# A change to a kernel

A Trainium2 kernel in raw Bass. Each change is traced through the code before it is run; then its result is given, and at the end why.

## The inputs

The reference program's inputs, by name, type and shape:

~~~text
x: float32 [4, 1024, 256]
ctx_1024: float32 [4, 64, 256]
mask_BxS2_bf0: bool [4, 64]
L0_attn_scaling: float32 [64]
L0_attn_qkv_w: float32 [1536, 256]
L0_attn_qkv_b: float32 [1536]
L0_attn_o_w: float32 [256, 1024]
L0_attn_o_b: float32 [256]
L0_xattn_Wq: float32 [256, 256]
L0_xattn_bq: float32 [256]
L0_xattn_Wkv: float32 [256, 512]
L0_xattn_bkv: float32 [512]
L0_xattn_Wout: float32 [256, 256]
L0_xattn_bout: float32 [256]
L0_ffn_signatures_raw: float32 [64, 256]
L0_ffn_knot_values: float32 [8]
L0_ffn_temperature: float32 [1]
L0_ffn_compress_w1: float32 [256, 64]
L0_ffn_compress_b1: float32 [64]
L0_ffn_compress_w2: float32 [64, 2]
L0_ffn_compress_b2: float32 [2]
L0_ffn_spline_w1: float32 [64, 2, 16]
L0_ffn_spline_b1: float32 [64, 16]
L0_ffn_spline_w2: float32 [64, 16, 1]
L0_ffn_spline_b2: float32 [64, 1]
L0_ffn_directions: float32 [64, 256]
L0_ffn_norm_gamma: float32 [256]
L0_ffn_norm_beta: float32 [256]
L0_ffn_output_scale: float32 [1]
~~~

## The kernel

This version passes the check below. Parts that the changes do not touch are left out, as marked.

~~~python
from contextlib import ExitStack
import concourse.bass as bass
import numpy as np
from concourse import mybir
F32 = mybir.dt.float32
F32R = mybir.dt.float32r
U8 = mybir.dt.uint8
ALU = mybir.AluOpType
ACT = mybir.ActivationFunctionType
AX = mybir.AxisListType
P = 128
B, SEQ, D = 4, 1024, 256
H, HD, KV = 16, 64, 4
CH = 512
# ... lines 15 to 17 left out
KC = D // P
KT = SEQ // P
PAIRS = H // 2
UNITS = CHUNKS * PAIRS
SC = 64
XH = 16
XHD = D // XH
HB = P // XHD
CL, TPC = 8, 8
TILES = CL * TPC
GRID, COMP, KNOTS = 16, 64, 8
# ... lines 29 to 31 left out
EARLY_R, EARLY, LATE, ALONE = "early float32r", "early", "late", "alone"
# ... lines 33 to 58 left out
TABLE_PARTS = {"sw1": (0, 2 * GRID), "sb1": (2 * GRID, GRID), "sw2": (3 * GRID, GRID), "sb2": (4 * GRID, 1),
               "directions": (SMALL, D)}
Q_AHEAD, MAX_AHEAD, SHIFT_AHEAD, PV_BEHIND, FINISH_BEHIND = 14, 11, 2, 2, 4
# ... lines 62 to 69 left out
    t, p = divmod(u, PAIRS)
    return t, p, t // PER_BATCH, p // 2
NT_TIMES = "tiles"
SIGNALS = {
# ... lines 74 to 82 stand in the diff
    "max_d": {"max_d": 2, "relu": 1}, "max_s": {"max_s": 2, "row_max": 2},
    "max_T": {"max_T": 1}, "max_rows": {"max_row": 1},
    "scores": {"key_scores": 2, "exp": 1}, "attend": {"attended": 2}, "raw_out": {"raw_out": 1},
    "add": {"prob_sum0": 1, "prob_sum1": 1},
    "sums": {"sums": 1}, "inv": {"ln_sum": 1, "inv_sum": 1}, "heads": {"heads_out": 1},
    "table_zero": {"table_zero": 1}, "bq2": {"bq2": 1}, "mask": {"mask_add": 2},
# ... lines 89 to 105 left out
BANK_FREE = {
# ... lines 107 to 114 left out
def signals_of(stage, key):
    if stage == "load":
        return {f"load_{key[0]}": 16}
    if stage == "load_x":
        return {"load_x_first" if key[0] == 1 else "load_x_in": 16}
# ... lines 120 to 126 stand in the diff
WORKSPACE = [""] * FIRST_HALF + ["_first", "_second"]
class Plan:
    def __init__(self):
        self.entries, self.seen = [], set()
        self.total, self.counts = {}, {}
        self.rings = {"max": [0], "key": [3], "misc": [2, 6, 7]}
        self.turn = {name: -1 for name in self.rings}
        self.holder, self.banks = {}, {}
    def put(self, stage, *key):
        entry = (stage, *key)
        assert entry not in self.seen, entry
        self.seen.add(entry)
        self.entries.append(entry)
        for name, times in signals_of(stage, key).items():
            start = self.total.get(name, 0)
            self.total[name] = start + times
            self.counts[(name, *entry)] = (start, start + times)
    def take(self, ring, entry, n, freed):
        banks = self.rings[ring]
        self.turn[ring] = (self.turn[ring] + 1) % len(banks)
        at = banks[self.turn[ring]]
        self.banks[(entry, n)] = at, self.holder.get(at)
        self.holder[at] = freed
    def put_in_bank(self, stage, *key):
        signal, taker, behind = BANK_FREE[stage]
        self.put(stage, *key)
        self.take("misc", (stage, *key), 0, (signal, (taker, *key), behind))
def x_prep(plan, t):
    yield LATE
    plan.put("x_stats", t)
    yield LATE
    plan.put("x_norm", t)
    yield LATE
    yield EARLY
    for c in range(KC):
        plan.put_in_bank("x_T", t, c)
        yield LATE
        plan.put("x_split", t, c)
        if c < KC - 1:
            yield EARLY
    if t >= 2 and t % PER_BATCH == 0:
        plan.put("load_x", t + 1)
def k_projection(plan, b, half, c):
    plan.put_in_bank("k_proj", b, half, c)
# ... lines 171 to 176 stand in the diff
    plan.put("k_low", b, half, c)
    plan.put("k_swap", b, half, c)
    if half and c and b < B - 1:
        plan.put("load_x", PER_BATCH * (b + 1))
def v_projection(plan, b, half, c):
    plan.put_in_bank("v_proj", b, half, c)
    yield LATE
    plan.put("v_split", b, half, c)
def q_projection(plan, u):
    plan.put_in_bank("q_proj", u)
    yield LATE
    plan.put("q_split", u)
def shift(plan, u):
    plan.put_in_bank("max_T", u)
    yield LATE
    plan.put("max_rows", u)
def finish(plan, u):
    plan.put_in_bank("sums", u)
    yield LATE
    plan.put("inv", u)
# ... lines 197 to 208 stand in the diff
    yield EARLY
    for m in range(KC):
        plan.put_in_bank("k2", m)
        yield LATE
        plan.put("k2T", m)
        yield EARLY
    for b in range(B):
        plan.put_in_bank("v2", b)
# ... lines 217 to 347 left out
class Lane:
    def __init__(self):
        self.work, self.wanted = [], {}
    def add(self, generator, phase=EARLY):
        self.work.append(generator)
        self.wanted[generator] = phase
    def go_on(self, at, phase):
        if at >= len(self.work) or self.wanted[self.work[at]] != phase:
            return False
        self.wanted[self.work[at]] = next(self.work[at], None)
        return True
    def go_on_all(self, phase):
        return any([self.go_on(at, phase) for at in range(len(self.work))])
    def tidy(self):
        self.work[:] = [g for g in self.work if self.wanted[g] is not None]
def run(generator):
# ... lines 364 to 399 stand in the diff
        at_step(start + 6 * KT, "preps", x_prep, 2 * b + 3)
        last = start + (PER_BATCH - 1) * period
        for half in range(2):
            for c in range(PER_BATCH):
                at_step(last + (4 * half + 4) * KT + 1 + 2 * c, "preps", k_projection, b + 1, half, c)
                at_step(last + (4 * half + 5) * KT + 2 + 2 * c, "preps", v_projection, b + 1, half, c)
    for t in range(CHUNKS - 1):
        at_step((t + 1) * period + FINISH_BEHIND + 1, "background", tail, t)
    return found
def attention(plan):
    units, preps, background = Lane(), Lane(), Lane()
# ... lines 411 to 416 left out
        for offset, make, phase in ((Q_AHEAD, q_projection, EARLY_R), (SHIFT_AHEAD, shift, EARLY),
                                    (-(KT - 1) - FINISH_BEHIND, finish, EARLY)):
# ... lines 419 to 421 left out
        for lane, make, args in extra.get(step, []):
# ... lines 423 to 451 left out
        for generator in lane.work:
            run(generator)
def last_tail(plan):
    plan.holder[4], plan.holder[1] = plan.holder[3], plan.holder[0]
    plan.rings["misc"] = [2, 6, 7, 3, 4, 0, 1]
    halves = [tail(plan, FIRST_HALF), tail(plan, SECOND_HALF)]
    for _ in range(HALF_AHEAD):
# ... lines 459 to 461 left out
class Workspace:
    def __init__(self, nt, first, allocate):
        self.nt, self.first = nt, first
        cols = nt * P
# ... lines 466 to 493 left out
    def wait_ge(self, semaphore, value):
        if value > self.passed.get(semaphore.name, 0):
            self.passed[semaphore.name] = value
            self.engine.wait_ge(semaphore, value)
def build(nc, ins, out):
    plan = Plan()
# ... lines 500 to 502 left out
    with ExitStack() as ctx:
        S = {name: ctx.enter_context(nc.semaphore(name)) for name in plan.total}
        def sb(name, shape, dtype=F32):
            return ctx.enter_context(nc.sbuf_tensor(name, shape, dtype))
# ... lines 507 to 513 stand in the diff
        def loaded(name):
            return after(f"load_{name}", "load", name)
        names = ["misc0", "attended", "misc1", "misc2"]
        max_scores = ctx.enter_context(nc.psum_tensor("max_scores", [P, 2, 512], F32))
        key_scores = ctx.enter_context(nc.psum_tensor("key_scores", [P, 2, 512], F32))
        banks = [max_scores[:, 0, :], max_scores[:, 1, :]] + [psum(name) for name in names]
        banks[3:3] = [key_scores[:, 0, :], key_scores[:, 1, :]]
        attended = banks[5]
        def bank(stage, *key, n=0):
            return banks[plan.banks[((stage, *key), n)][0]]
        def freed(stage, *key, n=0):
# ... lines 525 to 528 left out
            semaphore, value = after(signal, taker, *its_key)
            return semaphore, value - behind
        consts = sb("consts_sb", [P, P + 16 + HB])
# ... lines 532 to 536 left out
        def views(name, parts):
            tile, at, found = sb(name, [P, sum(n for _, n in parts)]), 0, []
# ... lines 539 to 542 left out
        columns, (q_bias, k_bias, bq2, bk2, scaling_column, cb1) = views("columns_sb", COLUMNS)
        rows_sb, (v_bias, o_bias, bout2, gamma, beta, cb2, knots, temperature, out_scale) = views("rows_sb", ROWS)
        minus_half = sb("minus_half", [P, NT])
        wq_hl = sb("wq_hl", [P, 2, KC, H * HD], F32R)
        wk_hl = sb("wk_hl", [P, 2, KC, KV * HD], F32R)
        wv_hl = sb("wv_hl", [P, 2, KC, KV * HD], F32R)
        wo = sb("wo", [P, PAIRS, D])
        x_in = sb("x_in", [P, NT, D])
        xT = [sb(f"xT{i}", [P, 2, KC, CH], F32R) for i in range(3)]
        k_max = sb("k_max", [P, 2, KV // 2, SEQ], F32R)
        k_chain = sb("k_chain", [P, 2, 2, KV // 2, SEQ], F32R)
# ... lines 554 to 565 left out
        wq2 = sb("wq2", [P, KC, D])
        wout2 = sb("wout2", [P, KC, D])
# ... lines 568 to 572 left out
        cw1 = sb("cw1_sb", [P, KC, COMP])
        cw2 = sb("cw2_sb", [COMP, 2])
# ... lines 575 to 596 left out
        staged = heads_out[:, :, :].rearrange("p a b -> p (a b)")[:, 0:KC * (H + 2 * KV) * HD]
        staged = staged.rearrange("p (c n) -> p c n", c=KC)
        setup_rows = main.b[:, 2:4, :].rearrange("p a b -> p (a b)")[:, 0:D + HD]
        bv2 = main.b[:, 2, :]
        wkv = main.a[:, :, :].rearrange("p a b -> p (a b)").rearrange("p (c n) -> p c n", c=KC)
        ctxT = main.b[:, 0:2, :]
# ... lines 603 to 606 left out
        def k_full(c):
            return x_words[:, c * CH:(c + 1) * CH]
        def k_diff(c):
# ... lines 610 to 612 left out
        def last_unit(b, half):
            return (b * PER_BATCH - 1) * PAIRS + 4 * half + 3
# ... lines 615 to 631 left out
        def _(sync):
            sp = Waits(sync)
            sources = {
# ... lines 635 to 644 left out
                "mask": (mask_words, ins["mask"].broadcast_to([P, B * SC // 4])),
                "sig": (raw_sig, ins["sigT"].rearrange("(c p) n -> p c n", p=P)),
                "cw1": (cw1[:, :, :], ins["cw1"].rearrange("(c p) n -> p c n", p=P)),
                "cw2": (cw2[:, :], ins["cw2"]),
            }
            for name, (at, n) in TABLE_PARTS.items():
                sources[name] = table[:, at:at + n], ins[name]
            def load(name):
# ... lines 653 to 659 stand in the diff
            def load_x(t):
                rows = ins["x"][t * CH:(t + 1) * CH, :].rearrange("(i p) d -> p i d", p=P)
                if t >= 2 and t % PER_BATCH == 0:
                    sp.wait_ge(*after("k_low", "k_low", t // PER_BATCH - 1, 1, 1))
                elif t >= 2:
                    sp.wait_ge(*after("x_T", "x_T", t - 1, KC - 1))
                sync.dma_start(x_of(t)[:, :, :], rows).then_inc(S["load_x_first" if t == 1 else "load_x_in"], 16)
            def residual(j):
                rows = ins["x"][rows_of(j), :].rearrange("(i p) d -> p i d", p=P)
                if j == 0:
                    sp.wait_ge(*after("v2", "v2", B - 1))
                elif j < FIRST_HALF:
                    sp.wait_ge(*after("x3", "x3", j - 1, NT // 2 - 1))
                else:
                    sp.wait_ge(*after("sums", "sums", UNITS - 1))
                    sp.wait_ge(*after("store", "store", FIRST_HALF - 1))
                sync.dma_start(spaces[j].a[:, :, :], rows).then_inc(S[f"residual{WORKSPACE[j]}"], 16)
            def store(j):
# ... lines 678 to 695 stand in the diff
            for j in (FIRST_HALF - 1, FIRST_HALF, SECOND_HALF):
                sp.wait_ge(*after(f"store{WORKSPACE[j]}", "store", j))
        @block.tensor
        def _(tensor):
# ... lines 700 to 709 left out
            def x_T(t, c):
                pe.wait_ge(*after("normed", "x_norm", t))
                pe.wait_ge(*freed("x_T", t, c))
                pe.wait_ge(*loaded("consts"))
                transposes(bank("x_T", t, c), x_of(t), NT, c).then_inc(S["x_T"])
            def k_proj(b, half, c):
# ... lines 716 to 718 left out
                pe.wait_ge(*after("xT_low", "x_split", t, KC - 1))
                pe.wait_ge(*after("weights_low", "split_k"))
                three_products(bank("k_proj", b, half, c)[:, :], lambda a, kc: wk_hl[:, a, kc, half * P:(half + 1) * P],
                               lambda a, kc: buf[:, a, kc, :]).then_inc(S["k_proj"])
            def v_proj(b, half, c):
# ... lines 724 to 726 left out
                pe.wait_ge(*after("xT_low", "x_split", t, KC - 1))
                pe.wait_ge(*after("weights_low", "split_v"))
                for i in range(NT):
                    done = three_products(
                        ps[:, i * n:(i + 1) * n], lambda a, kc, i=i: buf[:, a, kc, i * P:(i + 1) * P],
                        lambda a, kc: wv_hl[:, a, kc, half * n:(half + 1) * n])
                done.then_inc(S["v_proj"])
            def q_proj(u):
                t, p, _, _ = unit(u)
# ... lines 736 to 748 stand in the diff
                                  k_max[rows, place, g // 2, first:first + 512], start=True, stop=True).then_inc(S[signal])
            def max_d(u, i):
                pe.wait_ge(*freed("max_d", u, i))
                max_pair(u, i, 0, "max_d")
# ... lines 753 to 755 left out
            def max_T(u):
# ... lines 757 to 760 left out
                pe.wait_ge(*loaded("consts"))
                for i in range(NT):
                    done = tensor.transpose(ps[0:HD + 1, i * P:(i + 1) * P], row_max[u % 2][:, i, :], ident)
                done.then_inc(S["max_T"])
            def scores(u, kt):
                _, _, b, g = unit(u)
                half, keys = g // 2, slice(kt * P, (kt + 1) * P)
                high, low = q_high[u % 3], q_low[u % 3]
                pe.wait_ge(*freed("scores", u, kt))
                pe.wait_ge(*after("q_low", "q_split", u))
                pe.wait_ge(*after("k_swap", "k_swap", b, half, 1))
                for part, q in ((0, high), (0, low), (1, high)):
                    for head in range(2):
                        rows, place = rows_and_place(head, g)
                        last = part == 1 and kt
                        done = tensor.matmul(key_scores[:, head, :], k_chain[rows, place, part, half, keys], q[rows, :],
                                             start=kt == 0 and part == 0 and q is high, stop=bool(last), skip_group_check=True)
                        if last:
                            done.then_inc(S["key_scores"])
                if kt == 0:
                    pe.wait_ge(*after("max_row", "max_rows", u))
                    pe.wait_ge(*after("padding", "padding"))
                    for head in range(2):
                        rows = slice(head * HD, (head + 1) * HD)
                        tensor.matmul(key_scores[:, head, :], shift_ones[rows, :], shift_row[rows, :],
                                      start=False, stop=True, skip_group_check=True).then_inc(S["key_scores"])
            def attend(u, kt):
                _, _, b, g = unit(u)
                for head in range(2):
                    pe.wait_ge(*after("exp", "scores", u, kt))
                    pe.wait_ge(*after("v_all", "v_split", b, g // 2, 0))
                    pe.wait_ge(*after("v_all", "v_split", b, g // 2, 1))
                    if kt == 0:
                        pe.wait_ge(*after("raw_out", "raw_out", u - 1))
                    tensor.matmul(attended[head * HD:(head + 1) * HD, :], v_all[:, kt, g * HD:(g + 1) * HD],
                                  prob_slot(u, kt, head), start=kt == 0,
                                  stop=kt == KT - 1).then_inc(S["attended"])
            def sums(u):
# ... lines 799 to 801 left out
                for head in range(2):
                    pe.wait_ge(*after(f"prob_sum{head}", "add", u, KT - 1))
# ... lines 804 to 806 left out
            def k2(m):
                ps = bank("k2", m)
                pe.wait_ge(*freed("k2", m))
                pe.wait_ge(*loaded("wkv"))
                pe.wait_ge(*loaded("ctxT"))
# ... lines 812 to 823 left out
            def out_proj(j, i):
                t, ps = chunk_of(j), bank("out_proj", j, i)
                rows = slice((spaces[j].first + i) * P, (spaces[j].first + i + 1) * P)
# ... lines 827 to 837 left out
            def q2(j, m):
                ps, cols = bank("q2", j, m), tiles_of(j) * P
# ... lines 840 to 872 left out
            def projected2(j, pair):
                ps, cols = bank("projected2", j, pair), tiles_of(j) * P
# ... lines 875 to 893 left out
            def compress(j):
                ps, cols = bank("compress", j), tiles_of(j) * P
# ... lines 896 to 901 left out
            def comp(j):
# ... lines 903 to 905 left out
                pe.wait_ge(*loaded("cw2"))
# ... lines 907 to 918 left out
            def gathered(j, i):
                pe.wait_ge(*freed("gathered", j, i))
                pe.wait_ge(*after("pickT_done", "pickT_ev", j))
                for name in TABLE_PARTS:
                    pe.wait_ge(*loaded(name))
                tensor.matmul(bank("gathered", j, i)[:, 0:SMALL + D], spaces[j].pickT[:, i * P:(i + 1) * P],
                              table[:, :], start=True, stop=True).then_inc(S["gathered"])
            stages = {
# ... lines 927 to 937 left out
        def _(scalar):
            act = Waits(scalar)
            def exp_set():
                scalar.preload_act_table_set("natural_log_exp_and_others")
            def soft(k):
                return main.c[:, :, :].rearrange("p a b -> p (a b)")[:, k * (HD + 1):(k + 1) * (HD + 1)]
            def x_split(t, c):
# ... lines 945 to 952 stand in the diff
                scalar.activation(soft(5), soft(4), ACT.Ln).then_inc(S["softplus_ln"])
            def k_split(b, half, c):
                ps, bias = bank("k_proj", b, half, c), k_bias[:, half:half + 1]
                act.wait_ge(*after("k_proj", "k_proj", b, half, c))
                act.wait_ge(*loaded("columns"))
                if c == 0:
                    t = b * PER_BATCH
                    act.wait_ge(*after("x_T", "x_T", t + 1 if half == 0 and t else 0, KC - 1))
                    act.wait_ge(*after("k_low", "k_low", b - 1 + half, 1 - half, 1))
                    scalar.activation(k_full(c), ps[:, :], ACT.Identity, bias=bias).then_inc(S["k_full"])
                    scalar.activation(k_diff(c)[:, 0:P], ps[:, 0:P], ACT.Identity, bias=bias).then_inc(S["k_full"])
                else:
                    act.wait_ge(*after("k_low", "k_low", b, half, 0))
                    scalar.activation(k_full(c), ps[:, :], ACT.Identity, bias=bias).then_inc(S["k_full"])
                    act.wait_ge(*after("key_scores", "scores", last_unit(b, half), KT - 1))
                    scalar.activation(k_max[:, 0, half, 512:SEQ], ps[:, :], ACT.Identity, bias=bias).then_inc(S["k_full"])
            def k_high(b, half, c):
                act.wait_ge(*after("k_full", "k_split", b, half, c))
                act.wait_ge(*after("k_diff", "k_diff", b, half, c))
                act.wait_ge(*after("key_scores", "scores", last_unit(b, half), KT - 1))
                scalar.activation(k_chain[:, 0, 0, half, c * CH:(c + 1) * CH], k_diff(c), ACT.Copy).then_inc(S["k_high"])
# ... lines 974 to 980 stand in the diff
            def max_d(u, i):
                act.wait_ge(*after("max_d", "max_d", u, i))
                if i:
# ... lines 984 to 987 left out
            def max_rows(u):
                act.wait_ge(*after("max_T", "max_T", u))
                act.wait_ge(*after("key_scores", "scores", u - 1, 0))
# ... lines 991 to 993 left out
            def scores(u, kt):
                last_u, last_kt = prob_before(u, kt)
                act.wait_ge(*after("key_scores", "scores", u, kt))
# ... lines 997 to 1002 left out
            def raw_out_(u):
                act.wait_ge(*after("attended", "attend", u, KT - 1))
# ... lines 1005 to 1012 left out
            def k2T_(m):
                act.wait_ge(*after("k2", "k2", m))
                act.wait_ge(*loaded("columns"))
# ... lines 1016 to 1028 left out
            def q2_ev(j, m):
                cols = tiles_of(j) * P
# ... lines 1031 to 1040 left out
            def p2T(j, n):
                _, i = tile_of(j, n)
# ... lines 1043 to 1063 left out
            def gelu(j):
                act.wait_ge(*after("compressed", "compress", j))
                act.wait_ge(*loaded("columns"))
# ... lines 1067 to 1083 left out
            def gathered_ev(j, i):
                ps = bank("gathered", j, i)
                act.wait_ge(*after("gathered", "gathered", j, i))
                if 1 <= j < FIRST_HALF:
                    act.wait_ge(*after("spline", "spline", j - 1))
                scalar.activation(spaces[j].small[:, i, :], ps[:, 0:SMALL], ACT.Copy).then_inc(S["small"])
                act.wait_ge(*after("projected2", "projected2", j, tiles_of(j) // 2 - 1))
# ... lines 1091 to 1097 stand in the diff
            }
            exp_set()
            for stage, *key in plan.entries:
                if stage in stages:
                    stages[stage](*key)
        @block.vector
        def _(vector):
            dve = Waits(vector)
            def soft(k):
                return main.c[:, :, :].rearrange("p a b -> p (a b)")[:, k * (HD + 1):(k + 1) * (HD + 1)]
# ... lines 1108 to 1116 left out
            def normalise(space, src, dst):
                for i in range(space.nt):
                    vector.tensor_scalar(dst[:, i, :], src[:, i, :], space.moments[:, i, 0:1], space.rstd[:, 1, i:i + 1],
                                         ALU.subtract, ALU.mult).then_inc(S["normed"])
            def x_stats(t):
                dve.wait_ge(*x_loaded(t))
                dve.wait_ge(S["normed"], plan.counts.get(("normed", "x_norm", t), (0, 0))[0])
                measure(main, x_of(t), "x_stats", t)
            def x_norm(t):
                dve.wait_ge(*after("rstd", "x_stats", t))
                normalise(main, x_of(t), x_of(t))
            def x_split(t, c):
                dve.wait_ge(*after("x_T", "x_T", t, c))
                dve.wait_ge(*after("xT_high", "x_split", t, c))
# ... lines 1131 to 1152 stand in the diff
                vector.tensor_copy(scaling[:, HD:HD + 1], scaling_column).then_inc(S["softplus"])
                dve.wait_ge(S["softplus"], n + 2)
# ... lines 1155 to 1161 stand in the diff
                dve.wait_ge(S["softplus"], n + 6)
                vector.tensor_scalar(minus, u1, 1e-30, None, ALU.max).then_inc(S["softplus"])
                dve.wait_ge(S["softplus"], n + 7)
                vector.reciprocal(least, minus).then_inc(S["softplus"])
# ... lines 1166 to 1172 stand in the diff
                dve.wait_ge(S["softplus"], n + 11)
                vector.tensor_tensor(least, least, e_, ALU.mult).then_inc(S["softplus"])
                dve.wait_ge(S["softplus"], n + 12)
                vector.tensor_tensor(minus, minus, least, ALU.add).then_inc(S["softplus"])
                dve.wait_ge(S["softplus"], n + 13)
                vector.scalar_tensor_tensor(out=least, in0=scaling, scalar=0.0, in1=minus,
                                            op0=ALU.max, op1=ALU.add).then_inc(S["softplus"])
                dve.wait_ge(S["softplus"], n + 14)
# ... lines 1181 to 1191 stand in the diff
                dve.wait_ge(*loaded("rows"))
                dve.wait_ge(*after("attended", "attend", (b * PER_BATCH - 1) * PAIRS + 4 * half + 3, KT - 1))
                vector.tensor_tensor(
                    v_all[:, c * NT:(c + 1) * NT, half * n:(half + 1) * n],
                    bank("v_proj", b, half, c)[:, :].rearrange("p (i n) -> p i n", i=NT),
                    v_bias[:, half * n:(half + 1) * n].unsqueeze(1).broadcast_to([P, NT, n]),
                    ALU.add).then_inc(S["v_all"])
            def q_split(u):
                _, p, _, _ = unit(u)
                dve.wait_ge(*after("q_high", "q_split", u))
# ... lines 1202 to 1215 left out
            def add(u, kt):
                probabilities = prob_slot(u, kt, 0)
                dve.wait_ge(*after("exp", "scores", u, kt))
# ... lines 1219 to 1226 left out
            def bq2_():
                dve.wait_ge(*loaded("columns"))
                vector.tensor_scalar(bq2[:, :], bq2[:, :], XHD ** -0.5, None, ALU.mult).then_inc(S["bq2"])
            def mask():
                n = before("mask_add", "mask")
                dve.wait_ge(*loaded("mask"))
                vector.tensor_copy(mask_add[:, :], mask_u8).then_inc(S["mask_add"])
                dve.wait_ge(S["mask_add"], n + 1)
                vector.tensor_scalar(mask_add[:, :], mask_add[:, :], -3e38, 3.0, ALU.mult, ALU.mult).then_inc(S["mask_add"])
            def v2_block_(b):
# ... lines 1237 to 1240 left out
                for hh in range(2):
                    rows = slice(hh * SC, (hh + 1) * SC)
# ... lines 1243 to 1246 left out
            sig = route_w[:, :, CL:]
# ... lines 1248 to 1394 left out
            def first_max(j, which):
                nt, gate, top = tiles_of(j), spaces[j].gate, spaces[j].mag[:, :]
                src, dst = (gate[:, 6], gate[:, 7]) if which else (gate[:, 3], gate[:, 4])
# ... lines 1398 to 1423 left out
            def spline(j):
# ... lines 1425 to 1431 left out
                vector.tensor_tensor(h0, small[:, :, 0:GRID], by(0), ALU.mult).then_inc(S["spline"])
                vector.tensor_tensor(h1, small[:, :, GRID:2 * GRID], by(1), ALU.mult).then_inc(S["spline"])
# ... lines 1434 to 1438 left out
                vector.scalar_tensor_tensor(out=h1, in0=h0, scalar=0.0, in1=small[:, :, 3 * GRID:4 * GRID],
                                            op0=ALU.max, op1=ALU.mult).then_inc(S["spline"])
# ... lines 1441 to 1445 left out
                vector.tensor_scalar(mag[:, :], mag[:, :], out_scale[:, 0:1], None, ALU.mult).then_inc(S["spline"])
            def y(j):
# ... lines 1448 to 1450 left out
                for i in range(space.nt):
                    vector.scalar_tensor_tensor(
                        out=space.b[:, i, :], in0=space.directions[:, i, :], scalar=space.mag[:, i:i + 1],
                        in1=space.b[:, i, :], op0=ALU.mult, op1=ALU.add).then_inc(S["y"])
            def gamma_(j):
                space = spaces[j]
                dve.wait_ge(*after("moments", "stats", j, 3))
                for i in range(space.nt):
                    vector.scalar_tensor_tensor(
                        out=space.b[:, i, :], in0=space.b[:, i, :], scalar=space.moments[:, i, 0:1], in1=gamma[:, :],
                        op0=ALU.subtract, op1=ALU.mult).then_inc(S["gamma"])
            def beta_(j):
# ... lines 1463 to 1465 left out
                for i in range(space.nt):
                    vector.scalar_tensor_tensor(
                        out=space.b[:, i, :], in0=space.b[:, i, :], scalar=space.rstd[:, 1, i:i + 1], in1=beta[:, :],
# ... lines 1469 to 1475 stand in the diff
                "cal_b": cal_b, "cal_c": cal_c, "first_max": first_max, "pick_tiles": pick_tiles, "pick_one": pick_one,
                "spline": spline, "y": y, "gamma": gamma_, "beta": beta_,
            }
            for stage, *key in plan.entries:
                if stage in stages:
                    stages[stage](*key)
        @block.gpsimd
        def _(gpsimd):
# ... lines 1484 to 1495 left out
            def table_zero():
                gpsimd.memset(table[:, :], 0.0).then_inc(S["table_zero"])
            def rstd(space, stage, *key):
                pool.wait_ge(*after("moments", stage, *key))
                gpsimd.tensor_scalar(space.rstd[:, 0, :], space.moments[:, :, 1], EPS, None, ALU.add).then_inc(S["var_eps"])
                pool.wait_ge(*after("minus_half", "minus_half"))
                pool.wait_ge(*after("var_eps", stage, *key))
                gpsimd.tensor_tensor(space.rstd[:, 1, :], space.rstd[:, 0, :], minus_half[:, 0:space.nt],
                                     ALU.pow).then_inc(S["rstd"])
            def x_stats(t):
# ... lines 1506 to 1508 left out
            def k_diff_(b, half, c):
                base, keys, last = before("k_diff", "k_diff", b, half, c), k_full(c), CH - P
                pool.wait_ge(*after("k_full", "k_split", b, half, c))
                if c == 0:
                    gpsimd.tensor_tensor(k_diff(c)[:, P:CH], keys[:, P:CH], keys[:, 0:last], ALU.subtract).then_inc(S["k_diff"])
                else:
                    pool.wait_ge(*after("key_scores", "scores", last_unit(b, half), KT - 1))
                    gpsimd.tensor_tensor(k_max[:, 0, half, 0:512], k_full(0), keys, ALU.subtract).then_inc(S["k_diff"])
                    pool.wait_ge(S["k_diff"], base + 1)
                    gpsimd.tensor_tensor(k_diff(c)[:, 0:P], keys[:, 0:P], k_full(0)[:, last:CH], ALU.subtract).then_inc(S["k_diff"])
                    pool.wait_ge(S["k_diff"], base + 2)
                    gpsimd.tensor_tensor(k_diff(c)[:, P:CH], keys[:, P:CH], keys[:, 0:last], ALU.subtract).then_inc(S["k_diff"])
            def k_low(b, half, c):
                cols = slice(c * CH, (c + 1) * CH)
# ... lines 1523 to 1536 left out
            def heads(u):
                t, p, _, _ = unit(u)
# ... lines 1539 to 1571 left out
            stages = {
# ... lines 1573 to 1579 left out
            for stage, *key in plan.entries:
                if stage in stages:
                    pool.wait_ge(*previous)
                    make, signal = stages[stage]
                    make(*key)
                    previous = after(signal, stage, *key)
def kernel(**inputs):
# ... lines 1587 to 1590 left out
    consts = np.zeros((P, P + 16 + HB), np.float32)
# ... lines 1592 to 1626 left out
    for name, shape in INPUTS:
# ... lines 1628 to 1630 left out
        ins[name] = nc.dram_tensor(f"in_{name}", shape, mybir.dt.from_np(array.dtype), kind="ExternalInput").ap()
# ... lines 1632 to 1635 left out
~~~

## The check

Each version is built for the chip and then run in the instruction-level simulator with its race detector on. The run must end, and the outputs must be finite and agree with the reference within bounds. A version can fail by a data race, a semaphore race, a deadlock, NaN or inf, wrong values, a read of memory that it has not written, or a refusal by the build. The simulator fills memory that was never written with NaN and refuses most reads of bytes that still belong to an earlier tile.

## Change 1, to the kernel above

~~~diff
--- before.py
+++ after.py
@@ -74,9 +74,9 @@
     "ones": {"ones": 1}, "minus_half": {"minus_half": 1}, "padding": {"padding": 7},
     "x_stats": {"bn_stats": NT, "moments": NT, "var_eps": 1, "rstd": 1}, "x_norm": {"normed": NT},
     "x_T": {"x_T": 1}, "x_split": {"xT_high": 1, "xT_low": 1},
-    "split_q": {"weights_high": 1, "weights_low": 1}, "split_k": {"weights_high": 1, "weights_low": 1},
+    "scale_q": {"scaled": 1}, "split_q": {"weights_high": 1, "weights_low": 1}, "split_k": {"weights_high": 1, "weights_low": 1},
     "split_v": {"weights_high": 1, "weights_low": 1},
-    "scale_q": {"softplus": 18, "softplus_exp": 1, "softplus_ln": 1},
+    "softplus": {"softplus": 16, "softplus_exp": 1, "softplus_ln": 1},
     "k_proj": {"k_proj": 1}, "k_split": {"k_full": 2}, "k_high": {"k_high": 1}, "k_low": {"k_low": 1},
     "v_proj": {"v_proj": 1}, "v_split": {"v_all": 1},
     "q_proj": {"q_proj": 1}, "q_split": {"q_high": 1, "q_low": 1},
@@ -120,7 +120,9 @@
     if stage == "k_diff":
         return {"k_diff": 3 if key[2] else 1}
     if stage == "k_swap":
-        return {"k_swap": 16 * (4 if key[2] else 2)}
+        return {"k_swap": 16 * 2}
+    if stage == "max_swap":
+        return {"max_swap": 16 * 2}
     if stage in ("residual", "store"):
         return {f"{stage}{WORKSPACE[key[0]]}": 16}
     return {name: tiles_of(key[0]) if times == NT_TIMES else times for name, times in SIGNALS[stage].items()}
@@ -171,6 +173,8 @@
     yield LATE
     plan.put("k_split", b, half, c)
     plan.put("k_diff", b, half, c)
+    if c:
+        plan.put("max_swap", b, half)
     yield LATE
     plan.put("k_high", b, half, c)
     yield LATE
@@ -197,12 +201,6 @@
     yield LATE
     plan.put("heads", u)
 def setup(plan):
-    for name in ("wq2", "wout2", "wkv", "ctxT", "mask", "sig", "cw1", "cw2"):
-        plan.put("load", name)
-    plan.put("table_zero")
-    for name in TABLE_PARTS:
-        plan.put("load", name)
-    yield LATE
     yield LATE
     plan.put("bq2")
     plan.put("mask")
@@ -364,36 +362,46 @@
     for _ in generator:
         pass
 def prologue(plan):
-    for name in ("consts", "qkv_w", "columns", "setup_rows", "rows", "wo"):
+    for name in ("consts", "qkv_w", "columns", "setup_rows", "rows"):
         plan.put("load", name)
         if name == "consts":
             plan.put("load_x", 0)
             plan.put("load_x", 1)
     plan.put("ones")
     plan.put("minus_half")
-    first, second = x_prep(plan, 0), x_prep(plan, 1)
-    for generator, pieces in ((first, 4), (second, 2)):
-        for _ in range(pieces):
-            next(generator)
     plan.put("padding")
-    run(first)
+    plan.put("table_zero")
+    plan.put("x_stats", 0)
+    plan.put("x_norm", 0)
+    for c in range(KC):
+        plan.put_in_bank("x_T", 0, c)
+    plan.put("x_stats", 1)
+    for c in range(KC):
+        plan.put("x_split", 0, c)
+    plan.put("x_norm", 1)
     plan.put("split_k")
-    next(second)
-    plan.put("scale_q")
-    run(second)
-    plan.put("split_q")
+    for c in range(KC):
+        plan.put_in_bank("x_T", 1, c)
+        plan.put("x_split", 1, c)
+    plan.put("softplus")
+    for name in ("wkv", "ctxT", "mask", "sig", "wq2", "wout2", "cw1", "cw2", *TABLE_PARTS, "wo"):
+        plan.put("load", name)
+    plan.put("scale_q", 0)
+    plan.put("split_q", 0)
     for c in range(PER_BATCH):
         run(k_projection(plan, 0, 0, c))
+    plan.put("scale_q", 1)
+    plan.put("split_q", 1)
     plan.put("split_v")
 def work_at_steps():
     found = {}
     def at_step(step, lane, make, *args):
         found.setdefault(step, []).append((lane, make, args))
     period = PAIRS * KT
-    for make, half, first in ((v_projection, 0, 0), (k_projection, 1, 4), (v_projection, 1, 8)):
+    for make, half, first in ((v_projection, 0, -10), (k_projection, 1, -7), (v_projection, 1, 4)):
         for c in range(PER_BATCH):
             at_step(first + c, "preps", make, 0, half, c)
-    at_step(-Q_AHEAD, "background", setup)
+    at_step(KT, "background", setup)
     for b in range(B - 1):
         start = b * PER_BATCH * period
         at_step(start + 2 * KT, "preps", x_prep, 2 * b + 2)
@@ -507,7 +515,7 @@
         def psum(name):
             return ctx.enter_context(nc.psum_tensor(name, [P, 512], F32))
         def after(signal, stage, *key):
-            assert stage in ("load", "load_x", "residual", "store", "k_diff", "k_swap") or signal in SIGNALS[stage], (signal, stage)
+            assert stage in ("load", "load_x", "residual", "store", "k_diff", "k_swap", "max_swap") or signal in SIGNALS[stage], (signal, stage)
             return S[signal], plan.counts.get((signal, stage, *key), (0, 0))[1]
         def before(signal, stage, *key):
             return plan.counts[(signal, stage, *key)][0]
@@ -653,7 +661,7 @@
                 if name == "wkv":
                     sp.wait_ge(*after("x_T", "x_T", 1, KC - 1))
                 if name in ("mask", "sig"):
-                    sp.wait_ge(*after("softplus", "scale_q"))
+                    sp.wait_ge(*after("softplus", "softplus"))
                 if name in TABLE_PARTS:
                     sp.wait_ge(*after("table_zero", "table_zero"))
                 sync.dma_start(*sources[name]).then_inc(S[f"load_{name}"], 16)
@@ -678,18 +686,21 @@
                 sp.wait_ge(*after("x3", "x3", j, tiles_of(j) // 2 - 1))
                 rows = out[rows_of(j), :].rearrange("(i p) d -> p i d", p=P)
                 sync.dma_start(rows, spaces[j].b[:, :, :]).then_inc(S[f"store{WORKSPACE[j]}"], 16)
+            def swap(buffer, *at, signal):
+                for here, there in ((0, HD), (HD, 0)):
+                    sync.dma_start(buffer[(slice(there, there + HD), 1, *at)].bitcast(F32),
+                                   buffer[(slice(here, here + HD), 0, *at)].bitcast(F32)).then_inc(S[signal], 16)
+            def max_swap(b, half):
+                sp.wait_ge(S["k_diff"], before("k_diff", "k_diff", b, half, 1) + 1)
+                sp.wait_ge(*after("k_full", "k_split", b, half, 1))
+                sp.wait_ge(*after("key_scores", "scores", last_unit(b, half), KT - 1))
+                swap(k_max, half, slice(0, SEQ), signal="max_swap")
             def k_swap(b, half, c):
-                cols = slice(c * CH, (c + 1) * CH)
                 sp.wait_ge(*after("k_low", "k_low", b, half, c))
                 sp.wait_ge(*after("k_high", "k_high", b, half, c))
                 sp.wait_ge(*after("key_scores", "scores", last_unit(b, half), KT - 1))
-                for at, to in ((0, HD), (HD, 0)):
-                    if c:
-                        sync.dma_start(k_max[to:to + HD, 1, half, :].bitcast(F32),
-                                       k_max[at:at + HD, 0, half, :].bitcast(F32)).then_inc(S["k_swap"], 16)
-                    sync.dma_start(k_chain[to:to + HD, 1, :, half, cols].bitcast(F32),
-                                   k_chain[at:at + HD, 0, :, half, cols].bitcast(F32)).then_inc(S["k_swap"], 16)
-            stages = {"load": load, "load_x": load_x, "k_swap": k_swap, "residual": residual, "store": store}
+                swap(k_chain, slice(0, 2), half, slice(c * CH, (c + 1) * CH), signal="k_swap")
+            stages = {"load": load, "load_x": load_x, "k_swap": k_swap, "max_swap": max_swap, "residual": residual, "store": store}
             for stage, *key in plan.entries:
                 if stage in stages:
                     stages[stage](*key)
@@ -736,13 +747,13 @@
                 buf = xT[t % 3]
                 pe.wait_ge(*freed("q_proj", u))
                 pe.wait_ge(*after("xT_low", "x_split", t, KC - 1))
-                pe.wait_ge(*after("weights_low", "split_q"))
+                pe.wait_ge(*after("weights_low", "split_q", p // 2 > 0))
                 three_products(bank("q_proj", u)[:, :], lambda a, kc: wq_hl[:, a, kc, p * P:(p + 1) * P],
                                lambda a, kc: buf[:, a, kc, :]).then_inc(S["q_proj"])
             def max_pair(u, i, first, signal):
                 _, _, b, g = unit(u)
                 pe.wait_ge(*after("q_high", "q_split", u))
-                pe.wait_ge(*after("k_swap", "k_swap", b, g // 2, 1))
+                pe.wait_ge(*after("max_swap", "max_swap", b, g // 2))
                 for head in range(2):
                     rows, place = rows_and_place(head, g)
                     tensor.matmul(max_scores[:, head, :], q_high[u % 3][rows, i * P:(i + 1) * P],
@@ -945,8 +956,8 @@
                 act.wait_ge(*after("x_T", "x_T", t, c))
                 act.wait_ge(*after("q_proj", "q_proj", (t - 2) * PAIRS - 1))
                 scalar.activation(xT[t % 3][:, 0, c, :], bank("x_T", t, c)[:, :], ACT.Copy).then_inc(S["xT_high"])
-            def scale_q():
-                softs = before("softplus", "scale_q")
+            def softplus():
+                softs = before("softplus", "softplus")
                 act.wait_ge(S["softplus"], softs + 4)
                 scalar.activation(soft(3), soft(2), ACT.Exp).then_inc(S["softplus_exp"])
                 act.wait_ge(S["softplus"], softs + 5)
@@ -974,7 +985,7 @@
             def q_split(u):
                 _, p, _, _ = unit(u)
                 act.wait_ge(*after("q_proj", "q_proj", u))
-                act.wait_ge(*after("softplus", "scale_q"))
+                act.wait_ge(*after("softplus", "softplus"))
                 act.wait_ge(*after("key_scores", "scores", u - 3, KT - 1))
                 scalar.activation(q_high[u % 3][:, :], bank("q_proj", u)[:, :], ACT.Identity,
                                   bias=q_bias[:, p:p + 1]).then_inc(S["q_high"])
@@ -1091,7 +1102,7 @@
                 scalar.activation(spaces[j].directions[:, i, :], ps[:, SMALL:SMALL + D],
                                   ACT.Copy).then_inc(S["directions"])
             stages = {
-                "x_split": x_split, "scale_q": scale_q, "k_split": k_split, "k_high": k_high, "q_split": q_split,
+                "x_split": x_split, "softplus": softplus, "k_split": k_split, "k_high": k_high, "q_split": q_split,
                 "max_d": max_d, "max_rows": max_rows, "scores": scores, "raw_out": raw_out_, "inv": inv, "k2T": k2T_, "norm_ev": norm_ev, "q2_ev": q2_ev,
                 "exp2": exp2, "p2T": p2T, "out2": out2, "route_ev": route_ev, "gelu": gelu, "tanh_exp": tanh_exp,
                 "cal_exp": cal_exp, "pickT_ev": pickT_ev, "gathered_ev": gathered_ev,
@@ -1131,22 +1142,32 @@
                 dve.wait_ge(*after("q_proj", "q_proj", (t - 2) * PAIRS - 1))
                 vector.tensor_tensor(xT[t % 3][:, 1, c, :], bank("x_T", t, c)[:, :],
                                      xT[t % 3][:, 0, c, :].bitcast(F32), ALU.subtract).then_inc(S["xT_low"])
-            def split_weights(stage, dst, at):
+            def split_weights(dst, at, *stage):
                 src = staged[:, :, at:at + dst.shape[3]]
                 dve.wait_ge(*loaded("qkv_w"))
                 vector.tensor_copy(dst[:, 0], src).then_inc(S["weights_high"])
-                dve.wait_ge(*after("weights_high", stage))
+                dve.wait_ge(*after("weights_high", *stage))
                 vector.tensor_tensor(dst[:, 1], src, dst[:, 0].bitcast(F32), ALU.subtract).then_inc(S["weights_low"])
+            def q_columns(part):
+                return slice(0, 2 * P) if part == 0 else slice(2 * P, H * HD)
             def split_k():
-                split_weights("split_k", wk_hl, H * HD)
-            def split_q():
-                dve.wait_ge(*after("softplus", "scale_q"))
-                split_weights("split_q", wq_hl, 0)
+                split_weights(wk_hl, H * HD, "split_k")
+            def scale_q(part):
+                columns = q_columns(part)
+                wq = staged[:, :, columns].rearrange("p c (h d) -> p c h d", d=HD)
+                dve.wait_ge(*loaded("qkv_w"))
+                dve.wait_ge(*after("softplus", "softplus"))
+                vector.tensor_tensor(wq, wq, soft(1)[:, 0:HD].unsqueeze(1).unsqueeze(1).broadcast_to([P, KC, wq.shape[2], HD]),
+                                     ALU.mult).then_inc(S["scaled"])
+            def split_q(part):
+                columns = q_columns(part)
+                dve.wait_ge(*after("scaled", "scale_q", part))
+                split_weights(wq_hl[:, :, :, columns], columns.start, "split_q", part)
             def split_v():
-                split_weights("split_v", wv_hl, (H + KV) * HD)
-            def scale_q():
+                split_weights(wv_hl, (H + KV) * HD, "split_v")
+            def softplus():
                 scaling, minus, least, e_, u_, log_u, u1 = [soft(k) for k in range(7)]
-                n = before("softplus", "scale_q")
+                n = before("softplus", "softplus")
                 dve.wait_ge(*loaded("setup_rows"))
                 vector.tensor_copy(scaling[:, 0:HD], main.b[:, 3, 0:HD]).then_inc(S["softplus"])
                 dve.wait_ge(*loaded("columns"))
@@ -1155,7 +1176,7 @@
                 vector.tensor_scalar(minus, scaling, -1.0, None, ALU.mult).then_inc(S["softplus"])
                 dve.wait_ge(S["softplus"], n + 3)
                 vector.tensor_tensor(least, minus, scaling, ALU.min).then_inc(S["softplus"])
-                dve.wait_ge(*after("softplus_exp", "scale_q"))
+                dve.wait_ge(*after("softplus_exp", "softplus"))
                 vector.tensor_scalar(u_, e_, 1.0, None, ALU.add).then_inc(S["softplus"])
                 dve.wait_ge(S["softplus"], n + 5)
                 vector.tensor_scalar(u1, u_, -1.0, None, ALU.add).then_inc(S["softplus"])
@@ -1166,7 +1187,7 @@
                 dve.wait_ge(S["softplus"], n + 8)
                 vector.tensor_tensor(minus, least, e_, ALU.mult).then_inc(S["softplus"])
                 dve.wait_ge(S["softplus"], n + 9)
-                dve.wait_ge(*after("softplus_ln", "scale_q"))
+                dve.wait_ge(*after("softplus_ln", "softplus"))
                 vector.tensor_tensor(minus, minus, log_u, ALU.mult).then_inc(S["softplus"])
                 dve.wait_ge(S["softplus"], n + 10)
                 vector.tensor_scalar(least, u1, 0.0, None, ALU.is_equal).then_inc(S["softplus"])
@@ -1181,11 +1202,6 @@
                 vector.tensor_scalar(minus, least, R_SOFTPLUS_0 / HD ** 0.5, None, ALU.mult).then_inc(S["softplus"])
                 dve.wait_ge(S["softplus"], n + 15)
                 vector.tensor_scalar(q_bias[:, :], q_bias[:, :], minus[:, HD:HD + 1], None, ALU.mult).then_inc(S["softplus"])
-                dve.wait_ge(*loaded("qkv_w"))
-                for c in range(KC):
-                    wq = staged[:, c, 0:H * HD].rearrange("p (h d) -> p h d", d=HD)
-                    vector.tensor_tensor(wq, wq, minus[:, 0:HD].unsqueeze(1).broadcast_to([P, H, HD]),
-                                         ALU.mult).then_inc(S["softplus"])
             def v_split(b, half, c):
                 n = KV // 2 * HD
                 dve.wait_ge(*after("v_proj", "v_proj", b, half, c))
@@ -1469,7 +1485,7 @@
                         op0=ALU.mult, op1=ALU.add).then_inc(S["beta"])
             stages = {
                 "ones": ones_, "x_stats": x_stats, "x_norm": x_norm, "x_split": x_split, "split_k": split_k,
-                "split_q": split_q, "split_v": split_v, "scale_q": scale_q, "v_split": v_split,
+                "split_q": split_q, "split_v": split_v, "softplus": softplus, "scale_q": scale_q, "v_split": v_split,
                 "q_split": q_split, "max_s": max_s, "add": add, "bq2": bq2_, "mask": mask,
                 "v2_block": v2_block_, "sigs_a": sigs_a, "sigs_b": sigs_b, "x1": x1, "stats": stats, "norm": norm,
                 "soft2": soft2, "normal2": normal2, "x2": x2, "tanh_a": tanh_a, "tanh_b": tanh_b, "cal_a": cal_a,
~~~

### Trace

1. The diff in order.
 - SIGNALS: `scale_q` becomes `scaled`: 1; a new stage `softplus` counts 16, 1, 1.
 - `signals_of`: `k_swap` is 32 for either c; new `max_swap` is 32.
 - `k_projection`: `max_swap` is put after `k_diff` when c = 1.
 - `setup` loses its loads and `table_zero`; `prologue` takes them and is reordered, with scale and split of q in two parts.
 - `work_at_steps`: v half 0 at -10, k half 1 at -7, v half 1 at 4, `setup` at KT.
 - `after` admits `max_swap`; the `mask`/`sig` loads name `softplus`.
 - SP: `swap`, `max_swap`, `k_swap` on `k_max` and `k_chain`.
 - PE: `q_proj` waits for its own part; `max_pair` waits on `max_swap`.
 - ACT: renames. DVE: `split_weights`, `scale_q(part)`, `split_q(part)`; the scaling leaves `softplus`.

2. Does the `softplus` count still match? Increments: two copies (2), minus (3), least (4), u_ (5), u1 (6), max (7), reciprocal (8), two mults (10), is_equal (11), mult (12), add (13), max-add (14), minus (15), q_bias (16). The total of 16 agrees with SIGNALS. The removed loop gave the other 2 of 18.

3. Does `scale_q` read finished data? It waits `after("softplus", "softplus")`, the full 16, so `soft(1)`, which is `minus`, is written at 15. It scales columns 0:256 for part 0 and 256:1024 for part 1, in place in `staged`. `split_q` waits on `scaled` for its part before reading, and `split_weights` waits `weights_high` between copy and subtract. Columns 0:256 are pairs 0 and 1; `p // 2 > 0` is False for those and True for the rest, and as a key False equals 0 and True equals 1, so the lookup finds the part. The broadcast shape is [P, KC, heads, HD] on both inputs, in SBUF on VectorE, a legal form. Plan order of `weights_*` (split_k, split_q 0, split_q 1, split_v) is the DVE order. Closed.

4. Do the moved loads land on live bytes? `wkv` goes to `main.a` and waits on `x_T` of (1, KC-1); `ctxT` follows on SP into `main.b[:, 0:2]`, while `setup_rows` is `main.b[:, 2:4]`. `mask` and `sig` still wait for the whole of `softplus`. Table loads wait `table_zero`, which Pool does early in the prologue. The placement of `mask_words` and `raw_sig` is left out. Nothing here waits on a later SP item, so no cycle appears.

5. Does `max_swap` read written bytes? It reads `k_max[., 0, half, 0:SEQ]`. Columns 0:512 come from the first Pool subtract at c = 1, and it waits `before(...) + 1`. Columns 512:1024 come from the second ACT write in `k_split`, and it waits the full `k_full` for (b, half, 1). The write to place 1 waits on `key_scores` of the last unit that used it. The next batch's rewrite of place 0 by ACT and Pool also waits that `key_scores`, and PE issued that unit's `max_pair`, with its `max_swap` wait, before. That closes by the PE's order.

6. Is each `max_swap` wait met by one set of increments? First wait: (0, 0), value 32, at PE step about -11 (MAX_AHEAD = 11). The next increments are `max_swap(0, 1)`, which need `k_full` of (0, 1, 1), hence `k_proj(0, 1, 1)` on PE at step -4, after the PE passed the value 32. Ordered.

7. The same question for `k_swap`. Totals: (0,0,0) gives 0 to 32, (0,0,1) 32 to 64, (0,1,0) 64 to 96. The first waiter is `scores(0, 0)`: `pe.wait_ge(*after("k_swap", "k_swap", b, half, 1))`, value 64, at step 0. Can `k_swap(0, 1, 0)` increment before (0,0,1) has fully landed?

8. By hand: the generator for k half 1, c 0 starts at step -7. PE does `k_proj` there; the LATE phases then put `k_split` and `k_diff`, then `k_high`, then `k_low` and `k_swap`, about step -5. SP's waits before the DMA are `k_low(0,1,0)`, `k_high(0,1,0)` and `key_scores` of `last_unit(0, 1)` = -1, which is not in the plan, so 0. The printed waits of `k_split(0,1,0)` are `k_proj`, columns, `x_T` and `k_low(0,0,1)`; `k_high` waits `k_full`, `k_diff`, key_scores. None waits on `k_swap`. The body of `k_low` is partly left out (lines 1523 to 1536), and it writes another half of `k_chain`, with no visible need of that wait.

9. What ordered this before? Half 1 stood at step 4, so PE had passed `max_pair`'s and `scores`'s waits on `k_swap(0,0,1)` before `k_proj(0,1,0)`. Now `max_pair` waits only on `max_swap(0,0)`, issued before `k_swap(0,0,1)`, and `scores` comes at step 0, after -7. Both orders are gone.

10. Does the SP queue order completions instead? The Trainium skill, page DMA: Bandwidth & Descriptors, says completion is not FIFO per issuing engine, and warns that two DMAs in flight sharing a semaphore let a later one's early engine increments fill the count. So the value 64 can be reached with, say, 48 + some of (0,0,1) and some of (0,1,0). The code itself gives `load_x_first`, `residual_first` and `store_second` their own semaphores, which fits that model.

11. Later batches: half 0 at last + 33 and 35, half 1 at last + 65, while `scores` of the new batch begins at last + 64. PE passes the wait first, so the pattern is ordered there. Only batch 0 breaks.

12. `v_all` and `v_split`: DVE increments in order, and `attend` waits on both chunks; moving half 0 to -10 follows `split_v` in the prologue. No fault shows.

13. Forecast: the certain structural fault is the wait for 64 on `k_swap` in `scores(0, 0)`, which increments of `k_swap(0, 1, 0)` can meet. A read of unfinished `k_chain` bytes would be its consequence, but the semaphore itself is the first thing unordered. An unseen wait in `k_low` is the only escape.

Verdict before the run: it fails with a semaphore race (chance of passing: 12 in 100).

### Result

The version failed with a semaphore race.

~~~text
SemaphoreRace: PE (I-378) waits for semaphore $144 k_swap >= 64, which can be met by SP (I-86) (incremented it to 48), SP (I-87) (incremented it to 64) and also by SP (I-98) (incremented it to 112), SP (I-99) (incremented it to 128): on hardware the wait may pass after either.
~~~

## Trying a fix

Steps 7 to 9 found it. Values 48 and 64 are `k_swap(0, 0, 1)`; 112 and 128 are `k_swap(0, 1, 1)`, successor of the unlisted pair of step 8. A repair must order later swaps after counted ones; one SP wait covers every pair.

~~~diff
--- before.py
+++ after.py
@@ -700,4 +700,5 @@
                 sp.wait_ge(*after("k_high", "k_high", b, half, c))
                 sp.wait_ge(*after("key_scores", "scores", last_unit(b, half), KT - 1))
+                sp.wait_ge(S["k_swap"], before("k_swap", "k_swap", b, half, c))
                 swap(k_chain, slice(0, 2), half, slice(c * CH, (c + 1) * CH), signal="k_swap")
             stages = {"load": load, "load_x": load_x, "k_swap": k_swap, "max_swap": max_swap, "residual": residual, "store": store}
~~~

SP now issues each `k_swap` pair only after all earlier pairs have landed, so increments beyond 64 are ordered after those that PE counts. Totals stay as they are, and the new wait depends only on DMAs already issued, so no cycle arises. `max_swap` keeps the PE order of step 6. The remaining risk is a hidden second fault, such as `mask` or `sig` landing on `soft(1)` before `scale_q` reads it, or one in the moved `setup`. Chance of passing: 80 in 100.

The patched version passed the check.

The run confirms that with the new SP wait no increment beyond 64 can fill the count of the PE's wait; a chip did not run it. The patch cures the fault but adds order: c = 1 also waits for c = 0 to land, giving up that overlap and holding later SP work. "A repair must order later swaps after counted ones" is too strong: by the printed waits a semaphore per half, in `signals_of`, `k_swap` and `scores`, would also serve. The forecast's risks for `mask`, `sig` and `setup` guessed at left-out lines.

## Why change 1 failed

An increment that a wait does not count is safe when it is ordered after the wait or after the increments that the wait counted. The Trainium skill, "DMA: Bandwidth & Descriptors", gives the reason: two DMAs in flight that share a semaphore fill each other's count. A chip could therefore read unfinished `k_chain` bytes (not run). Before the change, half 1's place at step 4 and `max_pair`'s wait on `k_swap` protected these lines.

The trace in hindsight. Steps 7, 9 and 10 decided it, and they hold. The counts in steps 2, 7 and 11 agree with a recount. Steps 8 and 13 named `k_swap(0, 1, 0)` as the intruder; the message lists the DMAs of (0,1,1), and the same printed waits leave both pairs without an order.

The failing result settles the doubt in step 13: no unseen wait in `k_low` orders the listed swaps. Steps 6, 8 and 11 rest on left-out lines for the PE's step order and the LATE phases. The patched version left `max_swap` on one shared semaphore and passed, which agrees with step 6.

To carry over. When a change moves DMA work earlier or drops a wait on its semaphore, check for every remaining wait on that count whether the next increments are still ordered after it, or after the increments that it counts; an order that came only from the wait's place on the consumer's queue can be lost.
